# A change to a kernel

A Trainium2 kernel in Tile for eight cores. Each change is traced through the code before it is run; then its result is given, and at the end why.

## The inputs

From the reference program:

~~~python
kernel_name = 'mk_hybrid_d1_jaxref_r8_eeeca3'
~~~

The reference program's inputs, by name, type and shape, before any split over the cores:

~~~text
L0_attn_a_x: bfloat16 [4, 1024, 128]
L0_attn_a_wq: bfloat16 [128, 128]
L0_attn_a_aq: bfloat16 [16, 128]
L0_attn_a_bq: bfloat16 [128, 16]
L0_attn_a_wk: bfloat16 [128, 128]
L0_attn_a_ak: bfloat16 [16, 128]
L0_attn_a_bk: bfloat16 [128, 16]
L0_attn_a_wv: bfloat16 [128, 128]
L0_attn_a_av: bfloat16 [16, 128]
L0_attn_a_bv: bfloat16 [128, 16]
L0_attn_a_wo: bfloat16 [128, 128]
L0_attn_a_ao: bfloat16 [16, 128]
L0_attn_a_bo: bfloat16 [128, 16]
L0_attn_b_Wq: bfloat16 [128, 128]
L0_attn_b_bq: bfloat16 [128]
L0_attn_b_Wkd: bfloat16 [128, 64]
L0_attn_b_bkd: bfloat16 [64]
L0_attn_b_Wku: bfloat16 [32, 256]
L0_attn_b_bku: bfloat16 [256]
L0_attn_b_Wo: bfloat16 [128, 128]
L0_attn_b_bo: bfloat16 [128]
L0_ffn_router_w: bfloat16 [8, 128]
L0_ffn_w1: bfloat16 [8, 512, 128]
L0_ffn_w2: bfloat16 [8, 128, 512]
~~~

## The kernel

This version passes the check below. Lines that stand in the diff are not repeated here, as marked.

~~~python
import math
import ml_dtypes
import numpy as np
import concourse.bass as bass
from concourse import mybir
BF = mybir.dt.bfloat16
F32 = mybir.dt.float32
# ... lines 8 to 20 stand in the diff
    groups = [list(range(8))]
    bf = ml_dtypes.bfloat16
    eye = np.eye(128, dtype=bf)
    hm = np.zeros((128, 16), np.float32)
    for p in range(128):
        hm[p, p // 8] = 1.0
    kk = np.arange(128)[:, None]
    qq = np.arange(64)[None, :]
    dm = np.stack([(kk <= qq + 64 * p) for p in range(2)]).astype(bf)
# ... lines 30 to 390 stand in the diff
                    start=True, stop=True,
                )
# ... lines 393 to 420 stand in the diff
~~~

## The check

Each version is built for the chip and then run in the instruction-level simulator with its race detector on. The run must end, and the outputs must be finite and agree with the reference within bounds. A version can fail by a data race, a semaphore race, a deadlock, NaN or inf, wrong values, a read of memory that it has not written, or a refusal by the build. The simulator fills memory that was never written with NaN and refuses most reads of bytes that still belong to an earlier tile. Tile gives a tile its slot at its first write; tiles of one tag take their slots in the order in which the code first writes them, while other ready work may be reordered; a deadlock over slots is found when the kernel is built.

## Change 1, to the kernel above

~~~diff
--- before.py
+++ after.py
@@ -8,13 +8,29 @@
 U32 = mybir.dt.uint32
 ACT = mybir.ActivationFunctionType
 ALU = mybir.AluOpType
-AX = mybir.AxisListType
+ET = mybir.EngineType
 D = 128
 H = 16
 EPS = 1e-5
 SCALE = 1.0 / math.sqrt(8.0)
+KB = 1024
 def input_shard_spec():
     return {"L0_attn_a_x": (("core_a", "core_b"), None, None)}
+class Side:
+    def __init__(self):
+        self.q = []
+    def add(self, gen):
+        self.q.append(gen)
+    def step(self, n=1):
+        while n > 0 and self.q:
+            try:
+                next(self.q[0])
+                n -= 1
+            except StopIteration:
+                self.q.pop(0)
+    def drain(self):
+        while self.q:
+            self.step(1)
 def kernel(tc, ins, outs):
     nc = tc.nc
     out = outs[0]
@@ -30,361 +46,504 @@
     eye_d = nc.inline_tensor(eye, name="eye_c")
     hm_d = nc.inline_tensor(hm, name="hm_c")
     dm_d = nc.inline_tensor(dm, name="dm_c")
-    pid = nc.partition_id()
-    par = pid % 2
-    pair = pid - par
     with (
         tc.sbuf_pool(name="cst", bufs=1) as cst,
         tc.sbuf_pool(name="wk", bufs=2) as wk,
         tc.sbuf_pool(name="pp", bufs=1) as pp,
-        tc.psum_pool(name="psb", bufs=2) as psb,
-        tc.psum_pool(name="psa", bufs=2) as psa,
-        tc.psum_pool(name="psm", bufs=2) as psm,
+        tc.psum_pool(name="ps", bufs=1) as ps,
     ):
-        nc.scalar.preload_act_table_set("natural_log_exp_and_others")
+        cnt = {"big": 0, "hp": 0, "y": 0}
+        def big():
+            i = cnt["big"] % 3
+            cnt["big"] += 1
+            return ps.tile([128, 1024], F32, name=f"big{i}", offset=i * 4 * KB)
+        def hpt():
+            i = cnt["hp"] % 5
+            cnt["hp"] += 1
+            return ps.tile([128, 512], F32, name=f"hp{i}", offset=i * 2 * KB)
+        def yt():
+            i = cnt["y"] % 2
+            cnt["y"] += 1
+            return ps.tile([128, 2, 128], F32, name=f"y{i}", offset=(5 + i) * 2 * KB)
+        def acct():
+            return ps.tile([128, 2, H, 9], F32, name="acc", offset=12 * KB)
+        def misc(shape, dt):
+            return ps.tile(shape, dt, name="misc", offset=14 * KB)
+        def pro(i, shape, dt):
+            return ps.tile(shape, dt, name=f"pro{i}", offset=i * 2 * KB)
+        xin = ins["L0_attn_a_x"]
         xk = cst.tile([128, 8, D], BF, name="xk")
-        xin = ins["L0_attn_a_x"]
         xv = xin[0].rearrange("(k p) d -> p k d", p=128)
-        nc.sync.dma_start(out=xk[:, 0:4, :], in_=xv[:, 0:4, :])
-        nc.scalar.dma_start(out=xk[:, 4:8, :], in_=xv[:, 4:8, :])
         ident = cst.tile([128, 128], BF, name="ident")
-        nc.sync.dma_start(out=ident[:], in_=eye_d[:, :])
-        names = ["q", "k", "v", "o"]
         a4 = cst.tile([128, 128], BF, name="a4")
         b4 = cst.tile([128, 4, 32], BF, name="b4")
+        w4 = cst.tile([128, 4, 128], BF, name="w4")
+        hmt = cst.tile([128, 16], F32, name="hmt")
+        dmt = cst.tile([128, 64], BF, name="dmt")
+        xo = cst.tile([128, 4, D], BF, name="xo")
+        names = ["q", "k", "v", "o"]
         nc.vector.memset(b4[:], 0.0)
-        w4 = cst.tile([128, 4, 128], BF, name="w4")
-        for i, n in enumerate(names):
-            nc.sync.dma_start(out=w4[:, i, :], in_=ins[f"L0_attn_a_w{n}"][:, :])
-            nc.scalar.dma_start(out=a4[32 * i : 32 * i + 16, :], in_=ins[f"L0_attn_a_a{n}"][:, :])
-            nc.gpsimd.dma_start(out=b4[:, i, 0:16], in_=ins[f"L0_attn_a_b{n}"][:, :])
-        hmt = cst.tile([128, 16], F32, name="hmt")
-        nc.sync.dma_start(out=hmt[:], in_=hm_d[:, :])
-        dmt = cst.tile([128, 64], BF, name="dmt")
-        nc.sync.dma_start(out=dmt[:], in_=dm_d[bass.ds(par, 1), :, :].rearrange("a p f -> p (a f)"))
-        xo = cst.tile([128, 4, D], BF, name="xo")
+        def ld(eng, dst, src):
+            eng.dma_start(out=dst, in_=src)
+        def ldw(eng, i):
+            ld(eng, w4[:, i, :], ins[f"L0_attn_a_w{names[i]}"][:, :])
+        def lda(eng, i):
+            ld(eng, a4[32 * i : 32 * i + 16, :], ins[f"L0_attn_a_a{names[i]}"][:, :])
+        def ldb(eng, i):
+            ld(eng, b4[:, i, 0:16], ins[f"L0_attn_a_b{names[i]}"][:, :])
+        SP, AC, PL = nc.sync, nc.scalar, nc.gpsimd
+        ld(SP, xk[:, 0:4, :], xv[:, 0:4, :])
+        ld(AC, ident[:], eye_d[:, :])
+        ldw(SP, 0)
+        lda(AC, 0)
+        ldb(PL, 0)
+        ldw(SP, 1)
+        lda(AC, 1)
+        ldb(PL, 1)
+        ld(AC, xk[:, 4:8, :], xv[:, 4:8, :])
+        nc.scalar.preload_act_table_set("natural_log_exp_and_others")
+        ldb(PL, 2)
+        ldb(PL, 3)
+        ldw(SP, 2)
+        lda(SP, 2)
+        ld(SP, hmt[:], hm_d[:, :])
+        par = nc.sync.partition_id() % 2
+        ld(SP, dmt[:], dm_d[bass.ds(par, 1), :, :].rearrange("a p f -> p (a f)"))
+        ldw(SP, 3)
+        lda(SP, 3)
         xov = xin[0].rearrange("(t b a s) d -> b a s t d", b=2, a=2, s=64)
         for blk in range(2):
-            nc.sync.dma_start(
-                out=xo[64 * blk : 64 * blk + 64, :, :],
-                in_=xov[blk, bass.ds(par, 1)].rearrange("a s t d -> (a s) t d"),
+            ld(
+                SP, xo[64 * blk : 64 * blk + 64, :, :],
+                xov[blk, bass.ds(par, 1)].rearrange("a s t d -> (a s) t d"),
             )
         rw = cst.tile([8, 128], BF, name="rw")
-        nc.sync.dma_start(out=rw[:], in_=ins["L0_ffn_router_w"][:, :])
+        ld(SP, rw[:], ins["L0_ffn_router_w"][:, :])
+        w1t = cst.tile([128, 1, 4096], BF, name="w1t")
+        w2t = cst.tile([128, 4, 1024], BF, name="w2t")
+        nc.sync.dma_start_transpose(out=w1t[:], in_=ins["L0_ffn_w1"][:, :, :].rearrange("e f d -> (e f) d"))
+        nc.sync.dma_start_transpose(out=w2t[:], in_=ins["L0_ffn_w2"][:, :, :].rearrange("e d f -> (e d) f"))
         wqb = cst.tile([128, 128], BF, name="wqb")
-        nc.scalar.dma_start(out=wqb[:], in_=ins["L0_attn_b_Wq"][:, :])
+        ld(SP, wqb[:], ins["L0_attn_b_Wq"][:, :])
         wkd = cst.tile([128, 64], BF, name="wkd")
-        nc.scalar.dma_start(out=wkd[:], in_=ins["L0_attn_b_Wkd"][:, :])
+        ld(SP, wkd[:], ins["L0_attn_b_Wkd"][:, :])
         wku = cst.tile([65, 256], BF, name="wku")
-        nc.gpsimd.dma_start(out=wku[0:32, :], in_=ins["L0_attn_b_Wku"][:, :])
-        nc.gpsimd.dma_start(out=wku[32:64, :], in_=ins["L0_attn_b_Wku"][:, :])
-        nc.gpsimd.dma_start(out=wku[64:65, :], in_=ins["L0_attn_b_bku"][None, :])
+        ld(SP, wku[0:32, :], ins["L0_attn_b_Wku"][:, :])
+        ld(SP, wku[32:64, :], ins["L0_attn_b_Wku"][:, :])
+        ld(SP, wku[64:65, :], ins["L0_attn_b_bku"][None, :])
         wob = cst.tile([128, 128], BF, name="wob")
-        nc.scalar.dma_start(out=wob[:], in_=ins["L0_attn_b_Wo"][:, :])
+        ld(SP, wob[:], ins["L0_attn_b_Wo"][:, :])
         bqb = cst.tile([128, 1], BF, name="bqb")
-        nc.gpsimd.dma_start(out=bqb[:], in_=ins["L0_attn_b_bq"][:, None])
+        ld(SP, bqb[:], ins["L0_attn_b_bq"][:, None])
         bkb = cst.tile([128, 1], BF, name="bkb")
-        nc.gpsimd.dma_start(out=bkb[:], in_=ins["L0_attn_b_bku"][0:128][:, None])
+        ld(SP, bkb[:], ins["L0_attn_b_bku"][0:128][:, None])
         bkd = cst.tile([64, 1], BF, name="bkd")
-        nc.gpsimd.dma_start(out=bkd[:], in_=ins["L0_attn_b_bkd"][:, None])
+        ld(SP, bkd[:], ins["L0_attn_b_bkd"][:, None])
         bob = cst.tile([1, 128], BF, name="bob")
-        nc.gpsimd.dma_start(out=bob[:], in_=ins["L0_attn_b_bo"][None, :])
-        w1t = cst.tile([128, 1, 4096], BF, name="w1t")
-        nc.sync.dma_start_transpose(out=w1t[:], in_=ins["L0_ffn_w1"][:, :, :].rearrange("e f d -> (e f) d"))
-        w2t = cst.tile([128, 4, 1024], BF, name="w2t")
-        nc.sync.dma_start_transpose(out=w2t[:], in_=ins["L0_ffn_w2"][:, :, :].rearrange("e d f -> (e d) f"))
+        ld(SP, bob[:], ins["L0_attn_b_bo"][None, :])
         ones1 = cst.tile([1, 128], BF, name="ones1")
-        nc.vector.memset(ones1[:], 1.0)
         mhalf = cst.tile([128, 8], F32, name="mhalf")
-        nc.gpsimd.memset(mhalf[:], -0.5)
         econ = cst.tile([128, 2], F32, name="econ")
-        nc.gpsimd.memset(econ[:], math.e)
         iot = cst.tile([128, 8], F32, name="iot")
-        for e in range(8):
-            nc.gpsimd.memset(iot[:, e : e + 1], float(e))
         bkdf = cst.tile([64, 1], F32, name="bkdf")
-        nc.gpsimd.tensor_copy(bkdf[:], bkd[:])
-        p0 = [pp.tile([128, 4, 256], BF, name=f"p0_{i}") for i in range(3)]
-        p1 = [pp.tile([128, 4, 256], BF, name=f"p1_{i}") for i in range(2)]
+        epst = cst.tile([128, 1], F32, name="epst")
+        p0 = [pp.tile([128, 4, 256], BF, name=f"p0_{i}") for i in range(4)]
+        p1 = [pp.tile([128, 4, 256], BF, name=f"p1_{i}") for i in range(3)]
         p2 = [pp.tile([128, 8, 128], BF, name=f"p2_{i}") for i in range(2)]
-        p3 = pp.tile([128, 16, 128], BF, name="p3")
+        p3 = [pp.tile([128, 16, 128], BF, name=f"p3_{i}") for i in range(1)]
+        va = [cst.tile([128, 8, H, 9], BF, name=f"va{i}") for i in range(2)]
+        qm = cst.tile([128, H, 512], BF, name="qm")
+        kt = [cst.tile([128, 8, 128], BF, name=f"kt{i}") for i in range(2)]
+        xr = [cst.tile([128, 2, D], F32, name=f"xr{i}") for i in range(2)]
+        gla = [cst.tile([64, 8, 256], BF, name=f"gla{i}") for i in range(2)]
+        gl = [cst.tile([65, 4, 2, 64], BF, name=f"gl{i}") for i in range(2)]
+        bT = cst.tile([128, 128], BF, name="bT")
+        weff = cst.tile([128, 4, 128], BF, name="weff")
+        rT = cst.tile([128, 8], BF, name="rT")
+        xnT = cst.tile([128, 1024], BF, name="xnT")
+        qt = cst.tile([128, 512], BF, name="qt")
+        sched = tc.manual_schedule(engines={ET.PE, ET.Activation, ET.DVE, ET.Pool})
+        sched.__enter__()
+        nc.vector.memset(epst[:], EPS)
         for t in p1:
             nc.gpsimd.memset(t[:, :, 0:64], 0.0)
-        nc.gpsimd.memset(p3[:, :, 0:64], 0.0)
-        va = [cst.tile([128, 8, H, 9], BF, name=f"va{i}") for i in range(2)]
-        for t in va:
-            nc.gpsimd.memset(t[:, :, :, 8:9], 1.0)
-        def ln_stats(xt, n, tag):
-            st = wk.tile([128, n, 6], F32, name=f"st{tag}")
-            mv = wk.tile([128, n, 2], F32, name=f"mv{tag}")
-            rs = wk.tile([128, n], F32, name=f"rs{tag}")
-            for t in range(n):
-                nc.vector.bn_stats(st[:, t, :], xt[:, t, :])
-                nc.vector.bn_aggr(mv[:, t, :], st[:, t, :])
-            nc.vector.tensor_scalar(rs[:], mv[:, :, 1], EPS, None, op0=ALU.add)
-            nc.gpsimd.tensor_tensor(rs[:], rs[:], mhalf[:, 0:n], op=ALU.pow)
-            return mv, rs
-        def ln_T(xt, n, dst, tag):
-            mv, rs = ln_stats(xt, n, tag)
-            xn = wk.tile([128, n, D], BF, name=f"xn{tag}")
-            tp = psm.tile([128, n, 128], BF, name="misc")
-            for t in range(n):
+        nc.gpsimd.memset(va[0][:, :, :, 8:9], 1.0)
+        def init_late():
+            for t in p3:
+                nc.gpsimd.memset(t[:, :, 0:64], 0.0)
+            nc.gpsimd.memset(mhalf[:], -0.5)
+            nc.gpsimd.memset(econ[:], math.e)
+            for e in range(8):
+                nc.gpsimd.memset(iot[:, e : e + 1], float(e))
+            nc.gpsimd.memset(va[1][:, :, :, 8:9], 1.0)
+            for g in gl:
+                nc.gpsimd.memset(g[64:65], 1.0)
+            nc.gpsimd.memset(ones1[:], 1.0)
+            nc.gpsimd.tensor_copy(bkdf[:], bkd[:])
+        def ln_group(g):
+            st = wk.tile([128, 4, 6], F32, name="sta")
+            mv = wk.tile([128, 4, 2], F32, name="mva")
+            rs = wk.tile([128, 4], F32, name="rsa")
+            xn = wk.tile([128, 4, D], BF, name="xna")
+            x4 = xk[:, 4 * g : 4 * g + 4, :]
+            for t in range(4):
+                nc.vector.bn_stats(st[:, t, :], x4[:, t, :])
+                if t:
+                    nc.vector.bn_aggr(mv[:, t - 1, :], st[:, t - 1, :])
+            nc.vector.bn_aggr(mv[:, 3, :], st[:, 3, :])
+            yield
+            nc.scalar.activation(rs[:], mv[:, :, 1], ACT.Ln, bias=epst[:])
+            nc.scalar.activation(rs[:], rs[:], ACT.Exp, scale=-0.5)
+            yield
+            tp = pro(4 + g, [128, 4, 128], BF) if g == 0 else misc([128, 4, 128], BF)
+            for t in range(4):
                 nc.vector.tensor_scalar(
-                    xn[:, t, :], xt[:, t, :], mv[:, t, 0:1], rs[:, t : t + 1],
-                    op0=ALU.subtract, op1=ALU.mult,
+                    xn[:, t, :], x4[:, t, :], mv[:, t, 0:1], rs[:, t : t + 1], op0=ALU.subtract, op1=ALU.mult
                 )
                 nc.tensor.transpose(tp[:, t, :], xn[:, t, :], ident[:])
-            nc.vector.tensor_copy(dst, tp[:].rearrange("p n f -> p (n f)"))
-        bps = psm.tile([128, 128], F32, name="misc")
+                if g:
+                    yield
+            nc.vector.tensor_copy(xnT[:, 512 * g : 512 * g + 512], tp[:].rearrange("p n f -> p (n f)"))
+            yield
+        def weights_a(lst, pt):
+            for j, i in enumerate(lst):
+                nc.tensor.matmul(pt[:, j, :], lhsT=w4[:, i, :], rhs=ident[:], start=True, stop=False)
+                nc.tensor.matmul(
+                    pt[:, j, :], lhsT=a4[32 * i : 32 * i + 16, :], rhs=bT[32 * i : 32 * i + 16, :],
+                    start=False, stop=True,
+                )
+        par_pe = nc.tensor.partition_id() % 2
+        def q_proj(g, pt):
+            nc.tensor.matmul(
+                pt, lhsT=weff[:, 0, :],
+                rhs=xnT[:, 512 * g : 512 * g + 512].rearrange("p (k a s) -> p k a s", a=2, s=64)[
+                    :, :, bass.ds(par_pe, 1), :
+                ].rearrange("p k a s -> p k (a s)"),
+                start=True, stop=True,
+            )
+        def mask_q(src, h0, h1, half):
+            for h in range(h0, h1):
+                nc.vector.tensor_scalar(
+                    qm[:, h, 256 * half : 256 * half + 256], src, hmt[:, h : h + 1], None, op0=ALU.mult
+                )
+        def v_proj(g, k, pt):
+            nc.tensor.matmul(
+                pt, lhsT=xnT[:, 128 * (4 * g + k) : 128 * (4 * g + k) + 128], rhs=weff[:, 2, :], start=True, stop=True
+            )
+        lg0 = ln_group(0)
+        next(lg0)
+        bps = pro(0, [128, 128], F32)
         nc.tensor.matmul(bps[:], lhsT=b4[:].rearrange("p a b -> p (a b)"), rhs=ident[:], start=True, stop=True)
-        bT = cst.tile([128, 128], BF, name="bT")
         nc.scalar.mul(bT[:], bps[:], 1.0 / 16.0)
-        weff = cst.tile([128, 4, 128], BF, name="weff")
-        for i in range(4):
-            wps = psm.tile([128, 128], F32, name="misc")
-            nc.tensor.matmul(wps[:], lhsT=w4[:, i, :], rhs=ident[:], start=True, stop=False)
-            nc.tensor.matmul(
-                wps[:], lhsT=a4[32 * i : 32 * i + 16, :], rhs=bT[32 * i : 32 * i + 16, :],
-                start=False, stop=True,
-            )
-            nc.scalar.copy(weff[:, i, :], wps[:])
-        rps = psm.tile([128, 8], F32, name="misc")
-        nc.tensor.matmul(rps[:], lhsT=rw[:], rhs=ident[0:8, 0:8], start=True, stop=True)
-        rT = cst.tile([128, 8], BF, name="rT")
-        nc.scalar.copy(rT[:], rps[:])
-        qm = [cst.tile([128, H, 512], BF, name=f"qm{i}") for i in range(1)]
-        kt = [cst.tile([128, 8, 128], BF, name=f"kt{i}") for i in range(2)]
-        def mask_q(qmt, qt, lo, hi):
-            for h in range(H):
-                nc.vector.tensor_scalar(
-                    qmt[:, h, lo:hi], qt, hmt[:, h : h + 1], None, op0=ALU.mult
-                )
-        def attn_half(half, qmt, ktt, vat, finish):
-            q0 = half * 256
-            acc = psa.tile([128, 2, H, 9], F32, name="acc")
-            units = []
+        next(lg0)
+        wps = [pro(i, [128, 1, 128], F32) for i in (1, 2, 3)]
+        for i in range(2):
+            weights_a([i], wps[i])
+            nc.scalar.copy(weff[:, i : i + 1, :], wps[i][:])
+        weights_a([2], wps[2])
+        next(lg0)
+        qp = pro(0, [128, 256], F32)
+        q_proj(0, qp[:])
+        kp = pro(5, [128, 512], F32)
+        nc.tensor.matmul(kp[:], lhsT=weff[:, 1, :], rhs=xnT[:, 0:512], start=True, stop=True)
+        nc.scalar.copy(kt[0][:, 0:4, :].rearrange("p k s -> p (k s)"), kp[:])
+        nc.vector.tensor_copy(qt[:, 0:256], qp[:])
+        nc.scalar.copy(weff[:, 2:3, :], wps[2][:])
+        vp = pro(1, [128, 4, 128], F32)
+        for k in range(4):
+            v_proj(0, k, vp[:, k, :])
+        mask_q(qt[:, 0:256], 0, 4, 0)
+        nc.scalar.copy(va[0][:, 0:4, :, 0:8], vp[:].rearrange("p k (h d) -> p k h d", h=H))
+        def startup2():
+            for h in range(4, 16, 2):
+                mask_q(qt[:, 0:256], h, h + 2, 0)
+                yield
+            init_late()
+            yield from ln_group(1)
+            kp = misc([128, 512], F32)
+            nc.tensor.matmul(kp[:], lhsT=weff[:, 1, :], rhs=xnT[:, 512:1024], start=True, stop=True)
+            yield
+            nc.vector.tensor_copy(kt[0][:, 4:8, :].rearrange("p k s -> p (k s)"), kp[:])
+            yield
+            qp = misc([128, 256], F32)
+            q_proj(1, qp[:])
+            yield
+            nc.vector.tensor_copy(qt[:, 256:512], qp[:])
+            yield
+            for h in range(0, 8, 2):
+                mask_q(qt[:, 256:512], h, h + 2, 1)
+                yield
+            vp = misc([128, 4, 128], F32)
+            for k in range(4):
+                v_proj(1, k, vp[:, k, :])
+            yield
+            nc.vector.tensor_copy(va[0][:, 4:8, :, 0:8], vp[:].rearrange("p k (h d) -> p k h d", h=H))
+            yield
+            for h in range(8, 16, 2):
+                mask_q(qt[:, 256:512], h, h + 2, 1)
+                yield
+            wps = misc([128, 1, 128], F32)
+            weights_a([3], wps)
+            yield
+            nc.vector.tensor_copy(weff[:, 3:4, :], wps[:])
+            yield
+            rps = misc([128, 8], F32)
+            nc.tensor.matmul(rps[:], lhsT=rw[:], rhs=ident[0:8, 0:8], start=True, stop=True)
+            yield
+            nc.vector.tensor_copy(rT[:], rps[:])
+            yield
+        pc = [0, 0, 0, 0]
+        def units_of(half):
+            u = []
             for kb in range(4 * half):
                 for g in range(4):
-                    units.append((kb, None, range(4 * g, 4 * g + 4)))
+                    u.append((half, kb, None, range(4 * g, 4 * g + 4)))
             for r in range(4):
                 nh = (4, 4, 8, 16)[r]
                 for g in range(16 // nh):
-                    units.append((4 * half + r, r, range(nh * g, nh * g + nh)))
-            cnt = [0, 0, 0]
-            pend = []
-            first = [True]
-            def av(u):
-                kb, r, heads, pt = u
+                    u.append((half, 4 * half + r, r, range(nh * g, nh * g + nh)))
+            return u
+        def attention(ktt, vat, side, rate, after):
+            units = units_of(0) + units_of(1)
+            n_u = len(units)
+            sps, pts, accs = {}, {}, {}
+            def views(u, sp):
+                half, kb, r, heads = u
+                nh = len(heads)
+                if r == 1:
+                    v = sp[:].rearrange("p (b f) -> p b f", b=2)[:, :, 0:384].rearrange("p b (j n) -> p b j n", j=2)
+                    return v, (lambda j: v[:, j // 2, j % 2, :])
+                v = sp[:].rearrange("p (j n) -> p j n", j=nh)
+                return v, (lambda j: v[:, j, :])
+            def scores(i):
+                half, kb, r, heads = units[i]
+                n = 256 if r is None else 256 - 64 * r
+                sp = sps[i] = big()
+                _, sv = views(units[i], sp)
+                hi = 256 * half + 256
                 for j, h in enumerate(heads):
-                    if r in (None, 0, 1):
+                    nc.tensor.matmul(sv(j), lhsT=ktt[:, kb, :], rhs=qm[:, h, hi - n : hi], start=True, stop=True)
+            def softexp(i):
+                half, kb, r, heads = units[i]
+                nh = len(heads)
+                sp = sps.pop(i)
+                v, _ = views(units[i], sp)
+                ty = r or 0
+                pool = (p0, p1, p2, p3)[ty]
+                pt = pts[i] = pool[pc[ty] % len(pool)]
+                pc[ty] += 1
+                if ty == 1:
+                    o = pt[:, :, 64:256].rearrange("p (b j) n -> p b j n", b=2)
+                    dg = pt[:, :, 64:128]
+                elif ty == 3:
+                    o = pt[:, :, 64:128]
+                    dg = o
+                else:
+                    o = pt[:]
+                    dg = pt[:, :, 0:64]
+                nc.scalar.activation(o, v, ACT.Exp, scale=SCALE)
+                if r is not None:
+                    nc.vector.tensor_tensor(
+                        dg, dg, dmt[:].unsqueeze(1).to_broadcast([128, nh, 64]), op=ALU.mult
+                    )
+            def av(i):
+                half, kb, r, heads = units[i]
+                pt = pts.pop(i)
+                first = half not in accs
+                if first:
+                    accs[half] = acct()
+                acc = accs[half]
+                for j, h in enumerate(heads):
+                    if (r or 0) < 2:
                         blocks = [(0, pt[:, j, 0:128]), (1, pt[:, j, 128:256])]
                     else:
                         blocks = [(1, pt[:, j, :])]
                     for t, ap in blocks:
                         nc.tensor.matmul(
                             acc[:, t, h, :], lhsT=ap, rhs=vat[:, kb, h, :],
-                            start=first[0], stop=(kb == 4 * half + 3), skip_group_check=True,
+                            start=first, stop=(kb == 4 * half + 3), skip_group_check=True,
                         )
-                        first[0] = False
-            for kb, r, heads in units:
-                nh = len(heads)
-                sp = psb.tile([128, 1024], F32, name="big")
-                n = 256 if r is None else 256 - 64 * r
-                if r == 1:
-                    svm = sp[:].rearrange("p (b f) -> p b f", b=2)[:, :, 0:384].rearrange(
-                        "p b (j n) -> p b j n", j=2
-                    )
-                    sv = lambda j: svm[:, j // 2, j % 2, :]
-                else:
-                    s3 = sp[:].rearrange("p (j n) -> p j n", j=nh)
-                    sv = lambda j: s3[:, j, :]
-                for j, h in enumerate(heads):
-                    nc.tensor.matmul(
-                        sv(j), lhsT=ktt[:, kb, :], rhs=qmt[:, h, q0 + 256 - n : q0 + 256],
-                        start=True, stop=True,
-                    )
-                if r in (None, 0):
-                    pt = p0[cnt[0] % 3]
-                    cnt[0] += 1
-                    nc.scalar.activation(pt[:], s3, ACT.Exp, scale=SCALE)
-                    dg = pt[:, :, 0:64]
-                elif r == 1:
-                    pt = p1[cnt[1] % 2]
-                    cnt[1] += 1
-                    nc.scalar.activation(
-                        pt[:, :, 64:256].rearrange("p (b j) n -> p b j n", b=2), svm, ACT.Exp, scale=SCALE
-                    )
-                    dg = pt[:, :, 64:128]
-                elif r == 2:
-                    pt = p2[cnt[2] % 2]
-                    cnt[2] += 1
-                    nc.scalar.activation(pt[:], s3, ACT.Exp, scale=SCALE)
-                    dg = pt[:, :, 0:64]
-                else:
-                    pt = p3
-                    nc.scalar.activation(pt[:, :, 64:128], s3, ACT.Exp, scale=SCALE)
-                    dg = pt[:, :, 64:128]
-                if r is not None:
-                    nc.vector.tensor_tensor(
-                        dg, dg, dmt[:].unsqueeze(1).to_broadcast([128, nh, 64]), op=ALU.mult
-                    )
-                pend.append((kb, r, heads, pt))
-                if len(pend) > 1:
-                    av(pend.pop(0))
-            while pend:
-                av(pend.pop(0))
-            finish(half, acc)
-        def ctx_out(half, acc, wo_ap, xres, bias):
+                        first = False
+                if i + 1 == n_u or units[i + 1][0] != half:
+                    after(half, acc)
+            scores(0)
+            scores(1)
+            for i in range(n_u):
+                if units[i][0] == 1 and units[i - 1][0] == 0:
+                    side.drain()
+                softexp(i)
+                if i + 2 < n_u:
+                    scores(i + 2)
+                if i >= 1:
+                    av(i - 1)
+                side.step(rate(i))
+            av(n_u - 1)
+        def post_attn(half, acc, wo_ap, res, bias):
             rc = wk.tile([128, 2, H, 1], F32, name="rc")
             nc.vector.reciprocal(rc[:], acc[:, :, :, 8:9])
             cx = wk.tile([128, 2, H, 8], BF, name="cx")
             nc.vector.tensor_tensor(
                 cx[:], acc[:, :, :, 0:8], rc[:].to_broadcast([128, 2, H, 8]), op=ALU.mult
             )
-            tp = psm.tile([128, 2, 128], BF, name="misc")
+            def rest():
+                yield
+                tp = misc([128, 2, 128], BF)
+                for t in range(2):
+                    nc.tensor.transpose(tp[:, t, :], cx[:, t].rearrange("p h d -> p (h d)"), ident[:])
+                cT = wk.tile([128, 2, 128], BF, name="cT")
+                nc.vector.tensor_copy(cT[:], tp[:])
+                yield
+                yp = misc([128, 2, 128], F32)
+                for t in range(2):
+                    if bias is not None:
+                        nc.tensor.matmul(yp[:, t, :], lhsT=ones1[:], rhs=bias, start=True, stop=False)
+                    nc.tensor.matmul(yp[:, t, :], lhsT=cT[:, t, :], rhs=wo_ap, start=bias is None, stop=True)
+                nc.vector.tensor_tensor(xr[half][:], yp[:], res, op=ALU.add)
+                yield
+            return rest()
+        def ln_T(xt, dst, tag):
+            st = wk.tile([128, 2, 6], F32, name=f"st{tag}")
+            mv = wk.tile([128, 2, 2], F32, name=f"mv{tag}")
+            rs = wk.tile([128, 2], F32, name=f"rs{tag}")
+            xn = wk.tile([128, 2, D], BF, name=f"xn{tag}")
             for t in range(2):
-                nc.tensor.transpose(tp[:, t, :], cx[:, t].rearrange("p h d -> p (h d)"), ident[:])
-            cT = wk.tile([128, 2, 128], BF, name="cT")
-            nc.vector.tensor_copy(cT[:], tp[:])
-            yp = psm.tile([128, 2, 128], F32, name="misc")
+                nc.vector.bn_stats(st[:, t, :], xt[:, t, :])
             for t in range(2):
-                if bias is not None:
-                    nc.tensor.matmul(yp[:, t, :], lhsT=ones1[:], rhs=bias, start=True, stop=False)
-                nc.tensor.matmul(yp[:, t, :], lhsT=cT[:, t, :], rhs=wo_ap, start=bias is None, stop=True)
-            return yp
-        def moe_half(xr, tag):
-            xT = wk.tile([128, 256], BF, name=f"xT{tag}")
-            ln_T(xr, 2, xT[:], "m")
-            lp = psm.tile([128, 2, 8], F32, name="misc")
+                nc.vector.bn_aggr(mv[:, t, :], st[:, t, :])
+            nc.vector.tensor_scalar(rs[:], mv[:, :, 1], EPS, None, op0=ALU.add)
+            nc.gpsimd.tensor_tensor(rs[:], rs[:], mhalf[:, 0:2], op=ALU.pow)
+            yield
+            yield
+            for t in range(2):
+                nc.vector.tensor_scalar(
+                    xn[:, t, :], xt[:, t, :], mv[:, t, 0:1], rs[:, t : t + 1], op0=ALU.subtract, op1=ALU.mult
+                )
+            yield
+            tp = misc([128, 2, 128], BF)
+            for t in range(2):
+                nc.tensor.transpose(tp[:, t, :], xn[:, t, :], ident[:])
+            nc.vector.tensor_copy(dst, tp[:].rearrange("p n f -> p (n f)"))
+            yield
+        def pre_moe(half, box):
+            xT = wk.tile([128, 256], BF, name="xT")
+            comb = wk.tile([128, 2, 8], F32, name="comb")
+            box.append((xT, comb))
+            yield from ln_T(xr[half], xT[:], "m")
+            lp = misc([128, 2, 8], F32)
             for t in range(2):
                 nc.tensor.matmul(lp[:, t, :], lhsT=xT[:, 128 * t : 128 * t + 128], rhs=rT[:], start=True, stop=True)
             lg = wk.tile([128, 2, 8], F32, name="lg")
             nc.vector.tensor_copy(lg[:], lp[:])
+            yield
             mx = wk.tile([128, 2, 8], F32, name="mx")
             ix = wk.tile([128, 2, 8], U32, name="ix")
+            dd = wk.tile([128, 2], F32, name="dd")
+            ed = wk.tile([128, 2], F32, name="ed")
             for t in range(2):
                 nc.vector.max(mx[:, t, :], lg[:, t, :])
+            nc.vector.tensor_tensor(dd[:], mx[:, :, 1], mx[:, :, 0], op=ALU.subtract)
+            nc.gpsimd.tensor_tensor(ed[:], econ[:], dd[:], op=ALU.pow)
+            for t in range(2):
                 nc.vector.max_index(ix[:, t, :], mx[:, t, :], lg[:, t, :])
+            yield
             ixf = wk.tile([128, 2, 8], F32, name="ixf")
             nc.vector.tensor_copy(ixf[:], ix[:])
-            g = wk.tile([128, 2, 2], F32, name="g")
-            dd = wk.tile([128, 2], F32, name="dd")
-            nc.vector.tensor_tensor(dd[:], mx[:, :, 1], mx[:, :, 0], op=ALU.subtract)
-            ed = wk.tile([128, 2], F32, name="ed")
-            nc.gpsimd.tensor_tensor(ed[:], econ[:], dd[:], op=ALU.pow)
-            nc.vector.tensor_scalar(g[:, :, 1], ed[:], 1.0, None, op0=ALU.add)
-            nc.vector.reciprocal(g[:, :, 0], g[:, :, 1])
-            nc.vector.tensor_tensor(g[:, :, 1], g[:, :, 0], ed[:], op=ALU.mult)
-            comb = wk.tile([128, 2, 8], F32, name="comb")
+            o1 = wk.tile([128, 2, 8], F32, name="o1")
             oh = wk.tile([128, 2, 8], F32, name="oh")
             ib = iot[:].unsqueeze(1).to_broadcast([128, 2, 8])
-            nc.vector.tensor_tensor(comb[:], ib, ixf[:, :, 0:1].to_broadcast([128, 2, 8]), op=ALU.is_equal)
+            nc.vector.tensor_tensor(o1[:], ib, ixf[:, :, 0:1].to_broadcast([128, 2, 8]), op=ALU.is_equal)
             nc.vector.tensor_tensor(oh[:], ib, ixf[:, :, 1:2].to_broadcast([128, 2, 8]), op=ALU.is_equal)
-            nc.vector.tensor_tensor(comb[:], comb[:], g[:, :, 0:1].to_broadcast([128, 2, 8]), op=ALU.mult)
-            nc.vector.tensor_tensor(oh[:], oh[:], g[:, :, 1:2].to_broadcast([128, 2, 8]), op=ALU.mult)
-            nc.vector.tensor_tensor(comb[:], comb[:], oh[:], op=ALU.add)
-            def second(e, hT):
-                yp = psa.tile([128, 2, 128], F32, name="acc")
+            yield
+            g = wk.tile([128, 2, 2], F32, name="g")
+            nc.vector.tensor_tensor(oh[:], oh[:], ed[:].unsqueeze(2).to_broadcast([128, 2, 8]), op=ALU.mult)
+            nc.vector.tensor_scalar(g[:, :, 1], ed[:], 1.0, None, op0=ALU.add)
+            nc.vector.tensor_tensor(o1[:], o1[:], oh[:], op=ALU.add)
+            nc.vector.reciprocal(g[:, :, 0], g[:, :, 1])
+            yield
+            nc.vector.tensor_tensor(comb[:], o1[:], g[:, :, 0:1].to_broadcast([128, 2, 8]), op=ALU.mult)
+            yield
+        def moe(half, xT, comb, side, rate):
+            hps, hts, ys = {}, {}, {}
+            def mm1(g):
+                e, c2 = g // 2, g % 2
+                hp = hps[g] = hpt()
+                for c in range(2):
+                    f0 = 512 * e + 256 * c2 + 128 * c
+                    nc.tensor.matmul(
+                        hp[:, 256 * c : 256 * c + 256], lhsT=w1t[:, 0, f0 : f0 + 128], rhs=xT[:], start=True, stop=True
+                    )
+            def mm2(g):
+                e, c2 = g // 2, g % 2
+                hT = hts.pop(g)
+                if c2 == 0:
+                    ys[e] = yt()
+                y = ys[e]
                 for t in range(2):
-                    for c in range(4):
+                    for c in range(2):
                         nc.tensor.matmul(
-                            yp[:, t, :], lhsT=hT[:, c, 128 * t : 128 * t + 128],
-                            rhs=w2t[:, c, 128 * e : 128 * e + 128], start=c == 0, stop=c == 3,
+                            y[:, t, :], lhsT=hT[:, c, 128 * t : 128 * t + 128],
+                            rhs=w2t[:, 2 * c2 + c, 128 * e : 128 * e + 128],
+                            start=(c2 == 0 and t == 0 and c == 0), stop=(c2 == 1 and c == 1), skip_group_check=True,
                         )
-                for t in range(2):
-                    nc.vector.scalar_tensor_tensor(
-                        xr[:, t, :], yp[:, t, :], comb[:, t, e : e + 1], xr[:, t, :], op0=ALU.mult, op1=ALU.add
-                    )
-            pend = []
-            for e in range(8):
-                hp = psb.tile([128, 1024], F32, name="big")
-                for c in range(4):
-                    nc.tensor.matmul(
-                        hp[:, 256 * c : 256 * c + 256],
-                        lhsT=w1t[:, 0, 512 * e + 128 * c : 512 * e + 128 * c + 128], rhs=xT[:],
-                        start=True, stop=True,
-                    )
-                hT = wk.tile([128, 4, 256], BF, name="hT", bufs=3)
-                nc.scalar.activation(hT[:], hp[:].rearrange("p (c n) -> p c n", c=4), ACT.Gelu)
-                pend.append((e, hT))
-                if len(pend) > 1:
-                    second(*pend.pop(0))
-            while pend:
-                second(*pend.pop(0))
-        xnT = cst.tile([128, 1024], BF, name="xnT")
-        for g in range(2):
-            ln_T(xk[:, 4 * g : 4 * g + 4, :], 4, xnT[:, 512 * g : 512 * g + 512], "a")
-        par_pe = nc.tensor.partition_id() % 2
-        qps = psm.tile([128, 512], F32, name="misc")
-        nc.tensor.matmul(
-            qps[:], lhsT=weff[:, 0, :],
-            rhs=xnT[:].rearrange("p (k a s) -> p k a s", a=2, s=64)[:, :, bass.ds(par_pe, 1), :].rearrange(
-                "p k a s -> p k (a s)"
-            ),
-            start=True, stop=True,
-        )
-        qt = cst.tile([128, 512], BF, name="qt")
-        nc.vector.tensor_copy(qt[:], qps[:])
-        for g in range(2):
-            kps = psm.tile([128, 512], F32, name="misc")
-            nc.tensor.matmul(kps[:], lhsT=weff[:, 1, :], rhs=xnT[:, 512 * g : 512 * g + 512], start=True, stop=True)
-            nc.scalar.copy(kt[0][:, 4 * g : 4 * g + 4, :].rearrange("p k s -> p (k s)"), kps[:])
-            vps = psm.tile([128, 4, 128], F32, name="misc")
-            for k in range(4):
-                nc.tensor.matmul(
-                    vps[:, k, :], lhsT=xnT[:, 128 * (4 * g + k) : 128 * (4 * g + k) + 128], rhs=weff[:, 2, :],
-                    start=True, stop=True,
-                )
-            nc.scalar.copy(
-                va[0][:, 4 * g : 4 * g + 4, :, 0:8], vps[:].rearrange("p k (h d) -> p k h d", h=H)
-            )
-        mask_q(qm[0], qt[:], 0, 512)
-        xr = [cst.tile([128, 2, D], F32, name=f"xr{i}") for i in range(2)]
-        def finish_a(half, acc):
-            yp = ctx_out(half, acc, weff[:, 3, :], None, None)
-            nc.vector.tensor_tensor(xr[half][:], yp[:], xo[:, 2 * half : 2 * half + 2, :], op=ALU.add)
-        for half in range(2):
-            attn_half(half, qm[0], kt[0], va[0], finish_a)
-        gla = [cst.tile([64, 8, 256], BF, name=f"gla{i}") for i in range(2)]
-        gl = [cst.tile([65, 4, 2, 64], BF, name=f"gl{i}") for i in range(2)]
-        for g in gl:
-            nc.vector.memset(g[64:65], 1.0)
-        pair_v = nc.vector.partition_id()
-        pair_v = pair_v // 2
-        for half in range(2):
-            moe_half(xr[half], half)
+                if c2 == 1:
+                    for t in range(2):
+                        nc.vector.scalar_tensor_tensor(
+                            xr[half][:, t, :], y[:, t, :], comb[:, t, e : e + 1], xr[half][:, t, :],
+                            op0=ALU.mult, op1=ALU.add,
+                        )
+            for g in range(3):
+                mm1(g)
+            for g in range(16):
+                hp = hps.pop(g)
+                hT = hts[g] = wk.tile([128, 2, 256], BF, name="hT", bufs=4)
+                nc.scalar.activation(hT[:], hp[:].rearrange("p (c n) -> p c n", c=2), ACT.Gelu)
+                if g + 3 < 16:
+                    mm1(g + 3)
+                if g >= 1:
+                    mm2(g - 1)
+                side.step(rate(g))
+            mm2(15)
+        pair_v = nc.vector.partition_id() // 2
+        def latent(half):
             x3T = wk.tile([128, 256], BF, name="x3T")
-            ln_T(xr[half], 2, x3T[:], "b")
-            lp = psm.tile([64, 256], F32, name="misc")
+            yield from ln_T(xr[half], x3T[:], "b")
+            lp = misc([64, 256], F32)
             nc.tensor.matmul(lp[:], lhsT=wkd[:], rhs=x3T[:], start=True, stop=True)
             gm = wk.tile([64, 256], BF, name="gm")
             nc.scalar.activation(gm[:], lp[:], ACT.Gelu, bias=bkdf[:])
-            qps = psm.tile([128, 256], F32, name="misc")
+            yield
+            cm = tc.collective(replica_groups=groups, shared_outs=[gla[half][:]], sems=1)
+            cc = cm.__enter__()
+            (recv,) = cc.sems
+            n = cc.remote_dma_broadcast_einops(gla[half][:], gm[:], remote_sem=recv, repeat="R p f -> S p R f")
+            cc.wait_inc(recv, n, acquire=[gla[half][:]])
+            cm.__exit__(None, None, None)
+            qps = misc([128, 256], F32)
             nc.tensor.matmul(qps[:], lhsT=wqb[:], rhs=x3T[:], start=True, stop=True)
             qtb = wk.tile([128, 256], BF, name="qtb")
             nc.vector.tensor_scalar(qtb[:], qps[:], bqb[:, 0:1], None, op0=ALU.add)
-            mask_q(qm[0], qtb[:], 256 * half, 256 * half + 256)
-            with tc.collective(replica_groups=groups, shared_outs=[gla[half][:]], sems=1) as cc:
-                (recv,) = cc.sems
-                n = cc.remote_dma_broadcast_einops(
-                    gla[half][:], gm[:], remote_sem=recv, repeat="R p f -> S p R f"
-                )
-                cc.wait_inc(recv, n, acquire=[gla[half][:]])
+            yield
+            for h in range(0, 16, 2):
+                mask_q(qtb[:], h, h + 2, half)
+                yield
             nc.vector.tensor_copy(
                 gl[half][0:64].rearrange("p k a s -> p a k s"),
                 gla[half][:].rearrange("p (c a) (k s) -> p c a k s", a=2, s=64)[:, bass.ds(pair_v, 1)].rearrange(
                     "p c a k s -> p (c a) k s"
                 ),
             )
-            kps = psm.tile([128, 512], F32, name="misc")
+            yield
+            kps = misc([128, 512], F32)
             nc.tensor.matmul(
-                kps[:], lhsT=wku[0:64, 0:128], rhs=gl[half][0:64].rearrange("p k a s -> p (k a s)"), start=True, stop=True
+                kps[:], lhsT=wku[0:64, 0:128], rhs=gl[half][0:64].rearrange("p k a s -> p (k a s)"),
+                start=True, stop=True,
             )
             nc.vector.tensor_scalar(
-                kt[1][:, 4 * half : 4 * half + 4, :].rearrange("p k s -> p (k s)"), kps[:],
-                bkb[:, 0:1], None, op0=ALU.add,
-            )
-            vps = psm.tile([128, 4, 128], F32, name="misc")
+                kt[1][:, 4 * half : 4 * half + 4, :].rearrange("p k s -> p (k s)"), kps[:], bkb[:, 0:1], None,
+                op0=ALU.add,
+            )
+            yield
+            vps = misc([128, 4, 128], F32)
             for k in range(4):
                 nc.tensor.matmul(
                     vps[:, k, :], lhsT=gl[half][:, k].rearrange("p a s -> p (a s)"), rhs=wku[:, 128:256],
@@ -393,28 +552,57 @@
             nc.vector.tensor_copy(
                 va[1][:, 4 * half : 4 * half + 4, :, 0:8], vps[:].rearrange("p k (h d) -> p k h d", h=H)
             )
-        def finish_b(half, acc):
-            yp = ctx_out(half, acc, wob[:], None, bob[:])
-            nc.vector.tensor_tensor(xr[half][:], yp[:], xr[half][:], op=ALU.add)
-        for half in range(2):
-            attn_half(half, qm[0], kt[1], va[1], finish_b)
+            yield
         ob = [cst.tile([128, 8, 2, 128], BF, name=f"ob{i}") for i in range(2)]
         ov = out.rearrange("c (f t b a s) d -> f b a s c t d", f=2, t=2, b=2, a=2, s=64)
-        for half in range(2):
-            moe_half(xr[half], half + 2)
+        def output(half):
             om = wk.tile([128, 2, 128], BF, name="om")
             nc.vector.tensor_copy(om[:], xr[half][:])
-            with tc.collective(replica_groups=groups, shared_outs=[ob[half][:]], sems=1) as cc:
-                (recv,) = cc.sems
-                n = cc.remote_dma_broadcast_einops(
-                    ob[half][:].rearrange("p r t d -> p r (t d)"), om[:].rearrange("p t d -> p (t d)"),
-                    remote_sem=recv, repeat="R p f -> S p R f",
-                )
-                cc.wait_inc(recv, n, acquire=[ob[half][:]])
+            yield
+            cm = tc.collective(replica_groups=groups, shared_outs=[ob[half][:]], sems=1)
+            cc = cm.__enter__()
+            (recv,) = cc.sems
+            n = cc.remote_dma_broadcast_einops(
+                ob[half][:].rearrange("p r t d -> p r (t d)"), om[:].rearrange("p t d -> p (t d)"),
+                remote_sem=recv, repeat="R p f -> S p R f",
+            )
+            cc.wait_inc(recv, n, acquire=[ob[half][:]])
+            cm.__exit__(None, None, None)
+            yield
             obv = ob[half][:].rearrange("p (c a) t d -> p a c t d", a=2)
             for blk in range(2):
                 for a in range(2):
                     for t in range(2):
-                        (nc.sync if a == 0 else nc.scalar).dma_start(
+                        nc.sync.dma_start(
                             out=ov[half, blk, a][:, :, t], in_=obv[64 * blk : 64 * blk + 64, a, :, t]
                         )
+            yield
+        side = Side()
+        side.add(startup2())
+        boxes = [[], []]
+        def after_a(half, acc):
+            side.add(post_attn(half, acc, weff[:, 3, :], xo[:, 2 * half : 2 * half + 2, :], None))
+            side.add(pre_moe(half, boxes[half]))
+        attention(kt[0], va[0], side, lambda i: 3 if i < 11 else 1, after_a)
+        moe(0, *boxes[0][0], side, lambda g: 1)
+        side.drain()
+        side.add(latent(0))
+        moe(1, *boxes[1][0], side, lambda g: 1 if g < 12 else 2)
+        side.drain()
+        lat1 = latent(1)
+        for _ in range(5):
+            next(lat1)
+        side.add(lat1)
+        boxes = [[], []]
+        def after_b(half, acc):
+            side.add(post_attn(half, acc, wob[:], xr[half][:], bob[:]))
+            side.add(pre_moe(half, boxes[half]))
+        attention(kt[1], va[1], side, lambda i: 2 if i < 11 else 1, after_b)
+        moe(0, *boxes[0][0], side, lambda g: 1)
+        side.drain()
+        side.add(output(0))
+        moe(1, *boxes[1][0], side, lambda g: 1)
+        side.drain()
+        side.add(output(1))
+        side.drain()
+        sched.__exit__(None, None, None)
~~~

### Trace

**Step 1. The diff, hunk by hunk.**
- Hunk 1 drops `AX`, adds `ET`, `KB` and class `Side`, a queue of generators whose head alone is advanced.
- Hunk 2, PSUM: one pool `ps` with explicit offsets. `big0..2` lie at 0, 4 and 8 KiB, `hp0..4` at 0 to 8 KiB, `y0/y1` at 10 and 12 KiB, `acc` at 12 KiB, `misc` at 14 KiB, `pro{i}` at 2i KiB.
- Hunk 2, loads: reordered over the SP, ACT and Pool queues; transposes stay on SP.
- Hunk 2, schedule: `tc.manual_schedule` on PE, Activation, DVE and Pool.
- Hunk 2, prologue: LN group 0, q/k/v projections for 512 rows, and masks for four heads; the rest goes to `startup2`.
- Hunk 2, attention: the units of both halves become one list, with scores issued two units ahead and `side.step(rate(i))` after each unit.
- Hunk 2, later stages: `post_attn`, `pre_moe`, `moe` in 16 groups and `latent` become generators or loops with side work.
- Hunk 3: `output` and the driver that sequences everything.

**Step 2. PSUM geometry.** A bank is 2 KiB, eight per partition. `big2` ends at 12 KiB; `acc` is 2·16·9·4 = 1152 bytes in bank 6; `misc` is bank 7, at most 2048 bytes. `y1` shares bank 6 with `acc`. Does `y1` overwrite a live `acc`? `y1` is first written at e=1, in `moe`, while `post_attn` traces `rc` and `cx`, the only readers of `acc`, inside the last `av`. All traced accesses to the old tile come first, so this closes.

**Step 3. Prologue banks.** `bps` uses bank 0, `wps` banks 1, 2 and 3, `tp` bank 4, `kp` bank 5. `qp` reuses bank 0 after `nc.scalar.mul(bT[:], bps[:], 1.0 / 16.0)`. `vp` reuses bank 1 after `weff[:, 0:1, :]` was copied from it. `weff[:, 2:3, :]` is copied before `v_proj` reads it. `epst` is memset before `ln_group`. `a4` rows outside 32i..32i+15 are unwritten but never sliced.

**Step 4. The slots of `big`.** `scores(0)` takes slot 0 and `scores(1)` slot 1. At i=0, `softexp(0)` then `scores(2)` takes slot 2. At i=1, `scores(3)` takes slot 0, whose reader was `softexp(0)`. A middle trip, i=20: `scores(22)` takes slot 1, last read by `softexp(19)`. The last issue, `scores(37)` at i=35, takes slot 1, last read by `softexp(34)`. There is no cycle here.

**Step 5. Who writes `qm` before the scores read it?** The only writer is `mask_q`. Before attention the sole call is `mask_q(qt[:, 0:256], 0, 4, 0)`: heads 0, 1, 2 and 3, columns 0..255. Heads 4..15 are written by `for h in range(4, 16, 2):` inside `startup2`.

The driver does `side.add(startup2())`, which only appends a generator; its body has not begun. Then `attention(...)` starts. `units_of(0)` has no full blocks because `range(4 * half)` is empty. For r=0, `nh` is 4, so units 0..3 carry heads 0–3, 4–7, 8–11 and 12–15.

The loop is preceded by `scores(0)` and `scores(1)`. For unit 1, n=256, hi=256, and the operand is `qm[:, h, 0:256]` for h=4..7. No `side.step` has run. Those bytes have no writer at that point.

**Step 6. Could anything order the masks ahead of that matmul?** Dependencies are taken from the traced accesses. The matmul on head 4 is traced before the `tensor_scalar` that writes head 4, so the pair is a write after a read: the mask must wait for the matmul, not the reverse. Nor was `qm` filled elsewhere; there is no memset of it, it is a single tile of its own in `cst`, and `latent` writes it only much later. The suspicion therefore stands.

**Step 7. How far it extends.** At i=0, `scores(2)` runs before `side.step(3)`, so heads 8–11 are also unwritten. The three steps then write heads 4–9. At i=1, `scores(3)` reads heads 12–15 before the next three steps write 10–15. Thus twelve heads of the first diagonal block are read before any mask. At i=2, `scores(4)` returns to heads 0–3, which are valid; from there half 0 is complete.

**Step 8. The half-1 look-ahead.** `scores(11)` is issued at i=9, before the drain at i=11. Attention a has made 27 steps by then. Six masks, seven `ln_group` yields, four for kp and qp, and four mask steps make 21, so heads 0–7 are written for half 1 and kt is there too. Attention b has 18 steps against the 12 that `lat1` still needs. Both close.

**Step 9. Other first reads.** `init_late` runs at step 7, in trip i=2; `p3` is first read by `av(10)` at i=11. `va[0]` blocks 0–3 are written before attention. `boxes[0][0]` is filled by the steps from i=11 on: twelve are needed and 27 exist. `boxes[1][0]` gets 16 steps plus a drain.

**Step 10. Accumulation flags.** In `y` only c2=0, t=0, c=0 carries `start`; the Trainium skill's PSUM page says the first flag clears the bank's bits, so the t=1 columns overwrite first and then add. `acc` follows the same pattern, with `first` used once per half. Neither loses a sum.

**Step 11. Weighing.** The offset argument and the manual schedule belong to the builder, and the lines show no refusal or cycle. The read of `qm` heads 4–7 by `scores(1)` is certain on every schedule and is met at the start of attention. NaN would spread through `softexp(1)` afterwards if the read itself were let through, so NaN is the second reading of the same fault. The forecast is a failure by a read of memory never written.

Verdict before the run: it reads memory that it has not written, or goes out of bounds (chance of passing: 4 in 100).

### Result

The version read memory that it had not written, or went out of bounds.

~~~text
concourse.bass_interp.WorkerFailure: Worker process crashed during simulation: 1 (exit code 1), 2 (exit code 1), 3 (exit code 1), 4 (exit code 1), 5 (exit code 1), 6 (exit code 1), 7 (exit code 1), 8 (exit code 1)
Worker 1 raised RuntimeError: Attempt to read data for sbuf tensor qm_179 (id: 43) accessed memory that's uninitialized
(The other workers' errors are in this exception's `raised`, and on stderr.)
~~~

## Trying a fix

Step 5 found this fault: the tensor `qm_179` that worker 1 names is `qm`, and all 8 workers crash. Step 5 found this fault's cure too: Masks for heads 4 to 15 must be traced before `scores(1)`, so the patch lets the prologue issue them; a higher `rate` would come too late.

~~~diff
--- before.py
+++ after.py
@@ -253,10 +253,7 @@
         for k in range(4):
             v_proj(0, k, vp[:, k, :])
-        mask_q(qt[:, 0:256], 0, 4, 0)
+        mask_q(qt[:, 0:256], 0, 16, 0)
         nc.scalar.copy(va[0][:, 0:4, :, 0:8], vp[:].rearrange("p k (h d) -> p k h d", h=H))
         def startup2():
-            for h in range(4, 16, 2):
-                mask_q(qt[:, 0:256], h, h + 2, 0)
-                yield
             init_late()
             yield from ln_group(1)
~~~

All sixteen heads of columns 0 to 255 now have a writer before `scores(0)`. `startup2` loses six steps: its 25 remaining ones fit in the 27 taken before `scores(11)`, and heads 0 to 7 of the second half are ready after 15. No tile grows. The remaining risk is a second fault hidden behind the first, in the collectives or the offset tiles under the manual schedule; none shows in the lines, so a pass is likely. Chance of passing: 85 in 100.

The patched version passed the check.

The run confirms that the unwritten read is gone in simulation and that no second fault showed behind it; the patched version was not run on a chip. The patch cures the fault. It gives up deferring the masks of heads 4 to 15 into attention's side work. "must be traced before `scores(1)`" holds for heads 4 to 7 alone: heads 8 to 11 are due before `scores(2)`, 12 to 15 before `scores(3)`. By the printed lines heads 12 to 15 could have stayed in `startup2`: with heads 0 to 11 masked in the prologue, the first two steps of trip i=0 would write them before `scores(3)` (not run).

## Why change 1 failed

The rule that an unwritten read is refused comes from the stated check. A mask traced after its reader only becomes a later write, so dependency tracking cannot repair the order. The old kernel was protected by `mask_q(qm[0], qt[:], 0, 512)` before attention.

A chip would be harmed as well: the code makes the matmuls consume stale SBUF bytes as queries, giving wrong scores (not run).

The trace in hindsight. Step 1 is wrong in "q/k/v projections for 512 rows": only k and v cover 512 rows, while `qp` is `[128, 256]`, the 256 rows that `par_pe` selects. Step 7 holds when recounted: heads 4–9 after the first three steps, 10–15 after the next three.

Step 9 is right in "at step 7, in trip i=2": six yields precede `init_late`, and the advance that resumes after the sixth is the seventh. Its false words are "`p3` is first read by `av(10)` at i=11": unit 10 is the only r=3 unit of half 0, but `softexp(10)` reads `p3` first at i=10, through the mask product on `dg`, which the activation in `softexp(10)` has just written. Columns 0 to 63 of `p3`, which only `init_late` writes, are indeed first read by `av(10)`.

The patched version's pass shows no fault in the offsets and the manual schedule in simulation.

To carry over. When initialisation moves into a generator that a pipelined loop advances, count for each read of the loop, the look-ahead's included, the advances traced before it, and check that each slice it reads already has a traced writer.
